# A change to a kernel

A Trainium2 kernel in raw Bass. Each change is traced through the code before it is run; then its result is given, and at the end why.

## The inputs

From the reference program:

~~~python
kernel_name = 'mk_xattn_ffn_d1_seqx_r4_1e96a1'
~~~

The reference program's inputs, by name, type and shape:

~~~text
x: float32 [4, 512, 256]
ctx_1024: float32 [4, 512, 256]
L0_xattn_Wq: float32 [256, 256]
L0_xattn_Wk: float32 [256, 256]
L0_xattn_Wv: float32 [256, 256]
L0_ffn_router_w: float32 [256, 64]
L0_ffn_router_b: float32 [64]
L0_ffn_w1: float32 [64, 256, 64]
L0_ffn_b1: float32 [64, 64]
L0_ffn_w2: float32 [64, 64, 256]
L0_ffn_b2: float32 [64, 256]
L0_ffn_sw1: float32 [2, 256, 512]
L0_ffn_sb1: float32 [2, 512]
L0_ffn_sw2: float32 [2, 512, 256]
L0_ffn_sb2: float32 [2, 256]
~~~

## The kernel

This version passes the check below. Parts that the changes do not touch are left out, as marked.

~~~python
from contextlib import ExitStack
import numpy as np
import concourse.bass as bass
from concourse import mybir
F32 = mybir.dt.float32
F32R = mybir.dt.float32r
ALU = mybir.AluOpType
ACT = mybir.ActivationFunctionType
AX_X = mybir.AxisListType.X
P = 128
GAMMA, THETA, SCALE_BASE, EPS = 0.96875, 10000.0, 512.0, 1e-5
TOP = 8
def build(nc, x, ctxT, wqkv, router_w, router_b, w_ffn, b1T, b2, sb2T, ident, table_q, table_k, decay, out):
    _, BT, D = x.shape
    B, _, KT, L = ctxT.shape
    E = router_w.shape[2]
    CHUNKS = w_ffn.shape[0]
    TURNS = CHUNKS // 2
    ROUTED = E // 2
    H = P // 2
    LT = L // P
    T = B * L
    HALF = T // 2
    BLK = 512
    NBLK = HALF // BLK
    HT = HALF // P
    assert 2 * E == P and D == 256 and KT == 2 and L == BLK and NBLK == 2 and BT == B * LT
    cw_dram = nc.dram_tensor("cw_by_expert", [E, T], F32, kind="Internal").ap()
    with ExitStack() as st:
        def sb(name, shape, dt=F32):
            return st.enter_context(nc.sbuf_tensor(name, shape, dt))
        def sem(name):
            return st.enter_context(nc.semaphore(name))
        ps = [st.enter_context(nc.psum_tensor(f"ps{i}", [P, 2, BLK], F32)) for i in range(4)]
        x_sb = sb("x_sb", [P, BT, D])
        xn_hi = sb("xn_hi", [P, KT, T], F32R)
        xn_lo = sb("xn_lo", [P, KT, T], F32R)
        id_sb = sb("id_sb", [P, P])
        cT = sb("cT", [P, 2, KT, L])
        tabq_sb = sb("tabq_sb", [P, 2, L])
        tabk_sb = sb("tabk_sb", [P, 2, L])
# ... lines 42 to 49 left out
        xn2 = sb("xn2", [P, LT, D])
# ... lines 51 to 56 left out
        rot_q = [outT[:, i, :].rearrange("p (s l) -> p s l", l=L) for i in range(2)]
        rot_k = [cwb[:, i, :].rearrange("p (s l) -> p s l", l=L) for i in range(2)]
        v = sb("v", [P, LT, D])
        SOFF = [sum(L - P * j for j in range(m)) for m in range(LT + 1)]
# ... lines 61 to 66 left out
        rstd = sb("rstd", [P, 2, LT])
        shift = sb("shift", [P, 2, LT])
# ... lines 69 to 98 left out
        s_ident, s_tabq, s_tabk, s_decay = sem("s_ident"), sem("s_tabq"), sem("s_tabk"), sem("s_decay")
        s_w = [sem(f"s_win{i}") for i in range(3)]
        s_rw, s_rb, s_small = sem("s_rw"), sem("s_rb"), sem("s_small")
        s_x = [sem(f"s_xin{b}") for b in range(B)]
        s_ctx = [sem(f"s_ctxin{b}") for b in range(B)]
        s_whi, s_wlo, s_rwhi, s_rwlo = sem("s_whi"), sem("s_wlo"), sem("s_rwhi"), sem("s_rwlo")
        s_mh, s_sb2s = sem("s_mh"), sem("s_sb2s")
        s_b2hi, s_b2hilo = sem("s_b2hi"), sem("s_b2hilo")
        s_st1, s_mv1, s_ve1, s_rs1, s_sh1, s_xn = (
            sem("s_st1"), sem("s_mv1"), sem("s_ve1"), sem("s_rs1"), sem("s_sh1"), sem("s_xn"))
        s_pxT, s_xThi, s_xTlo = sem("s_pxT"), sem("s_xThi"), sem("s_xTlo")
        s_cThi, s_cTlo = sem("s_cThi"), sem("s_cTlo")
        s_pq, s_pk, s_pv = sem("s_pq"), sem("s_pk"), sem("s_pv")
        s_rotq, s_rotk, s_q, s_k, s_v = sem("s_rotq"), sem("s_rotk"), sem("s_q"), sem("s_k"), sem("s_v")
        s_ps, s_sc = sem("s_ps"), sem("s_sc")
        s_po, s_x2 = sem("s_po"), sem("s_x2")
        s_st2, s_mv2, s_ve2, s_rs2, s_sh2, s_xn2 = (
            sem("s_st2"), sem("s_mv2"), sem("s_ve2"), sem("s_rs2"), sem("s_sh2"), sem("s_xn2"))
        s_px2T, s_x2Thi, s_x2Tlo = sem("s_px2T"), sem("s_x2Thi"), sem("s_x2Tlo")
        s_lgp = sem("s_lgp")
        s_plg, s_lg, s_lmax, s_lsh, s_ex = sem("s_plg"), sem("s_lg"), sem("s_lmax"), sem("s_lsh"), sem("s_ex")
        s_top, s_rest, s_sel, s_tsum, s_rsum, s_cw = (
            sem("s_top"), sem("s_rest"), sem("s_sel"), sem("s_tsum"), sem("s_rsum"), sem("s_cw"))
        s_pcw, s_cwT, s_cwhi, s_cwlo = sem("s_pcw"), sem("s_cwT"), sem("s_cwhi"), sem("s_cwlo")
        s_cwout = [sem(f"s_cwout{b}") for b in range(B)]
# ... lines 124 to 132 left out
        def f32(ap):
            return ap.bitcast(F32)
        def three(pe, dst, l_hi, l_lo, r_hi, r_lo, first, last):
            pe.matmul(dst, l_hi, r_lo, start=first, stop=False)
            pe.matmul(dst, l_lo, r_hi, start=False, stop=False)
            return pe.matmul(dst, l_hi, r_hi, start=False, stop=last)
        def score_ps(m):
            n = L - m * P
            return ps[0][:, m, 0:n] if m < 2 else ps[1][:, 0, (m - 2) * 2 * P:(m - 2) * 2 * P + n]
# ... lines 142 to 150 left out
        @block.sync
        def _(sp):
            def load_x(b):
                sp.dma_start(x_sb[:, b * LT:(b + 1) * LT, :], x[:, b * LT:(b + 1) * LT, :]).then_inc(s_x[b], 16)
            def load_w(i):
                sp.dma_start(w_raw[:, i], wqkv[:, i]).then_inc(s_w[i], 16)
            load_w(1)
            sp.dma_start(cT[:, 0], ctxT[0]).then_inc(s_ctx[0], 16)
            load_x(0)
            load_w(2)
            sp.dma_start(id_sb[:], ident).then_inc(s_ident, 16)
            sp.dma_start(tabk_sb[:], table_k).then_inc(s_tabk, 16)
            load_x(1)
            load_w(0)
            sp.dma_start(tabq_sb[:], table_q).then_inc(s_tabq, 16)
            sp.dma_start(cT[:, 1], ctxT[1]).then_inc(s_ctx[1], 16)
            sp.dma_start(decay_sb[:], decay).then_inc(s_decay, 16)
            sp.dma_start(rw_raw[:], router_w).then_inc(s_rw, 16)
            sp.dma_start(rb_sb[:], router_b.partition_broadcast(P)).then_inc(s_rb, 16)
            for i in range(NBLK):
                sp.dma_start(b1_sb[:, i], b1T).then_inc(s_small, 16)
            sp.dma_start(sb2_sb[:], sb2T).then_inc(s_small, 16)
            for i in range(2):
                sp.dma_start(b2_raw[i * E:(i + 1) * E, :], b2).then_inc(s_small, 16)
            for b in range(2, B):
                load_x(b)
                sp.wait_ge(s_cTlo, b - 1)
                sp.dma_start(cT[:, b % 2], ctxT[b]).then_inc(s_ctx[b], 16)
            def load_w1(c, slot):
                sp.dma_start(w1_raw[:, slot], w_ffn[bass.ds(c, 1), :, 0:KT * P]
                             .rearrange("o p (k h) -> p (o k) h", k=KT)).then_inc(s_w1in[slot], 16)
            def step(half, i, first, shared):
                for slot in range(2):
                    c = i * 2 + slot
                    g = c + half * CHUNKS
                    ahead = (c + 1) % CHUNKS if isinstance(c, int) else c + 1
                    if not (half and isinstance(c, int) and c == CHUNKS - 1):
                        if not (half == 0 and first and slot == 0):
                            sp.wait_ge(s_w1lo, g)
                        load_w1(ahead, 1 - slot)
                    if not (first and half == 0):
                        sp.wait_ge(s_w2lo, g - 1)
                    sp.dma_start(w2_raw[:, slot], w_ffn[bass.ds(c, 1), :, KT * P:]
                                 .rearrange("o p n -> p (o n)")).then_inc(s_w2in[slot], 16)
                    if shared:
                        continue
                    if first and slot == 0:
                        for b in range(half * NBLK, (half + 1) * NBLK):
                            sp.wait_ge(s_cwout[b], 16)
                        if half == 0:
                            sp.wait_ge(s_k, B)
                    if not (first and half == 0):
                        sp.wait_ge(s_hcw, NBLK * (c + half * ROUTED - 1))
                    for e in range(2):
                        sp.dma_start(cwb[e * H:(e + 1) * H, slot, :],
                                     cw_dram[bass.ds(c * 2 + e, 1), half * HALF:(half + 1) * HALF]
                                     .broadcast_to([H, HALF])).then_inc(s_cwb[slot], 16)
# ... lines 208 to 210 left out
            for n in range(NBLK, 2 * NBLK):
                sp.wait_ge(s_y, n + 1)
                rows = slice(n * LT, (n + 1) * LT)
                sp.dma_start(out[:, rows], x_sb[:, rows]).then_inc(s_store[1], 16)
            sp.wait_ge(s_store[1], 16 * NBLK)
        @block.tensor
        def _(pe):
            def transpose_x(b, dst):
                pe.wait_ge(s_xn, b + 1)
                for k in range(KT):
                    for t in range(LT):
                        last = pe.transpose(dst[:, k, t * P:(t + 1) * P], xn[:, t, k * P:(k + 1) * P], id_sb[:])
                last.then_inc(s_pxT, 1)
            def project(which, dst, src_hi, src_lo, done):
                for par in range(2):
                    for k in range(KT):
                        cols = slice(par * P, (par + 1) * P)
                        last = three(pe, dst[:, par, :], w_hi[:, which, k, cols], w_lo[:, which, k, cols],
                                     src_hi[:, k, :], src_lo[:, k, :], k == 0, k == KT - 1)
                last.then_inc(done, 1)
            def project_q(b):
                pe.wait_ge(s_xTlo, b + 1)
                if b >= 1:
                    pe.wait_ge(s_sc, 2 * b - 1)
                project(0, ps[0], xT_hi, xT_lo, s_pq)
            def project_k(b):
                pe.wait_ge(s_cTlo, b + 1)
                if b >= 1:
                    pe.wait_ge(s_sc, 2 * b)
                project(1, ps[1], cT_hi, cT_lo, s_pk)
            def project_v(b):
                if b >= 1:
                    pe.wait_ge(s_x2, b)
                for t in range(LT):
                    for k in range(KT):
                        rows = slice(t * P, (t + 1) * P)
                        last = three(pe, ps[3][:, t // 2, (t % 2) * D:(t % 2 + 1) * D], cT_hi[:, k, rows],
                                     cT_lo[:, k, rows], w_hi[:, 2, k, :], w_lo[:, 2, k, :], k == 0, k == KT - 1)
                last.then_inc(s_pv, 1)
            def scores(b, pair):
                for m in (2 * pair, 2 * pair + 1):
                    for par in range(2):
                        last = pe.matmul(score_ps(m), k_[:, par, m * P:(m + 1) * P], q[:, par, m * P:L],
                                         start=par == 0, stop=par == 1)
                last.then_inc(s_ps, 1)
            def attend(b):
                pe.wait_ge(s_sc, 2 * b + 2)
                pe.wait_ge(s_v, b + 1)
                for t in range(LT):
                    for m in range(t + 1):
                        at = SOFF[m] + (t - m) * P
                        last = pe.matmul(ps[3][:, t // 2, (t % 2) * D:(t % 2 + 1) * D], sc[:, at:at + P],
                                         v[:, m, :], start=m == 0, stop=m == t)
                last.then_inc(s_po, 1)
            def transpose_x2(b):
                pe.wait_ge(s_xn2, b + 1)
                if b >= 1:
                    pe.wait_ge(s_lg, b)
                if b == B - 2:
                    pe.wait_ge(s_cwlo, 1)
                for k in range(KT):
                    for t in range(LT):
                        last = pe.transpose(ps[2][:, k, t * P:(t + 1) * P], xn2[:, t, k * P:(k + 1) * P], id_sb[:])
                last.then_inc(s_px2T, 1)
            def logits(b):
                pe.wait_ge(s_x2Tlo, b + 1)
                if b == 0:
                    pe.wait_ge(s_rwlo, 1)
                for t in range(LT):
                    rows = slice(b * L + t * P, b * L + (t + 1) * P)
                    dst = ps[2][:, 0, t * 2 * E:(t + 1) * 2 * E]
                    for k in range(KT):
                        pe.matmul(dst, xn_hi[:, k, rows], rw[:, k].rearrange("p h e -> p (h e)"),
                                  start=k == 0, stop=False)
                        last = pe.matmul(dst[:, 0:E], xn_lo[:, k, rows], rw[:, k, 0, :],
                                         start=False, stop=k == KT - 1)
                last.then_inc(s_plg, 1)
            def transpose_cw(b, dst):
                pe.wait_ge(s_cw, b + 1)
                for t in range(LT):
                    last = pe.transpose(dst[:, t * P:(t + 1) * P], cw[:, b % 2, t], id_sb[:])
                last.then_inc(s_pcw, 1)
            pe.wait_ge(s_wlo, 1)
            project_k(0)
            pe.wait_ge(s_ident, 16)
            transpose_x(0, ps[2])
            pe.wait_ge(s_wlo, 2)
            project_v(0)
            pe.wait_ge(s_wlo, 3)
            project_q(0)
            pe.wait_ge(s_rotk, 1)
            transpose_x(1, ps[1])
            for b in range(B):
                pe.wait_ge(s_q, b + 1)
                pe.wait_ge(s_k, b + 1)
                scores(b, 0)
                pe.wait_ge(s_xTlo, min(b + 2, B))
                scores(b, 1)
                if b == B - 1:
                    transpose_cw(1, ps[1][:, 1, :])
                if b >= 1:
                    transpose_x2(b - 1)
                if b + 1 < B:
                    project_q(b + 1)
                    project_k(b + 1)
                attend(b)
                if b >= 1:
                    logits(b - 1)
                if b == B - 2:
                    transpose_cw(0, ps[2][:, 1, :])
                if b + 2 < B:
                    pe.wait_ge(s_rotk, b + 2)
                    transpose_x(b + 2, ps[1])
                if b + 1 < B:
                    project_v(b + 1)
            def up(half, slot):
# ... lines 327 to 332 left out
            def down_part(slot, g, k, n, end):
                cols = slice(k * P, (k + 1) * P)
                return three(pe, ps[2 + k][:, n, :], w2_hi[:, slot, cols], w2_lo[:, slot, cols],
                             h_hi[:, slot, n, :], h_lo[:, slot, n, :], False, end)
# ... lines 337 to 345 left out
            def bias(half, k):
                for n in range(NBLK):
                    rows = slice(half * HALF + n * BLK, half * HALF + (n + 1) * BLK)
                    dst, cols = ps[2 + k][:, n, :], slice(k * P, (k + 1) * P)
                    pe.matmul(dst, b2_hilo[:, cols], cw_hi[:, rows], start=True, stop=False)
                    pe.matmul(dst, b2_hilo[0:E, cols], cw_lo[:, rows], start=False, stop=False)
# ... lines 352 to 359 left out
                            last = pe.transpose(ps[1 + n][:, t // 2, (t % 2) * D + k * P:(t % 2) * D + (k + 1) * P],
                                                outT[:, k, at:at + P], id_sb[:])
                    last.then_inc(s_pout, 1)
            def first_down():
                transpose_x2(B - 1)
                pe.wait_ge(s_x2, B)
                pe.wait_ge(s_cwlo, B - 2)
                pe.wait_ge(s_b2hilo, 2)
                bias(0, 1)
                pe.wait_ge(s_w2lo, 1)
                pe.wait_ge(s_hlo, 1)
                down_part(0, 0, 1, 0, False)
                logits(B - 1)
                pe.wait_ge(s_hlo, 2)
                down_part(0, 0, 1, 1, False)
                pe.wait_ge(s_lg, B)
                bias(0, 0)
                for n in range(NBLK):
                    last = down_part(0, 0, 0, n, False)
                last.then_inc(s_down, 1)
            def step(half, i, first, shared):
                for slot in range(2):
                    c = i * 2 + slot
                    g = c + half * CHUNKS
                    pe.wait_ge(s_w1lo, g + 1)
                    if not first:
                        pe.wait_ge(s_silu, NBLK * (g - 1))
                    elif half and slot == 0:
                        pe.wait_ge(s_cwhi, B)
                        pe.wait_ge(s_cwlo, B)
                    elif half:
                        pe.wait_ge(s_y, 1)
                    up(half, slot)
                    if first and slot == 0:
                        if half:
                            output(0)
                        continue
                    if first and half == 0:
                        first_down()
                        continue
                    if first:
                        pe.wait_ge(s_y, 2)
                        for k in range(KT):
                            bias(half, k)
                    elif half == 0 and isinstance(c, int) and c == CHUNKS - 1:
                        pe.wait_ge(s_silu, NBLK * g)
                        for j in range(NBLK):
                            transpose_cw(NBLK + j, ps[0][:, j, :])
                    down(1 - slot, g - 1, False)
# ... lines 409 to 413 left out
        def _(act):
            def w_split(i):
                act.wait_ge(s_w[i], 16)
                act.copy(w_hi[:, i], w_raw[:, i]).then_inc(s_whi, 1)
            def ctx_hi(b):
                act.wait_ge(s_ctx[b], 16)
                if b >= 1:
                    act.wait_ge(s_pv, b)
                act.copy(cT_hi[:], cT[:, b % 2]).then_inc(s_cThi, 1)
            def x_hi(b, src):
                act.wait_ge(s_pxT, b + 1)
                if b >= 1:
                    act.wait_ge(s_pq, b)
                act.copy(xT_hi[:], src[:]).then_inc(s_xThi, 1)
            def normalise(b, which, dst, s_shift, s_used, s_done):
                act.wait_ge(s_shift, b + 1)
                if b >= 1:
                    act.wait_ge(s_used, b)
                for t in range(LT):
                    last = act.activation(dst[:, t, :], x_sb[:, b * LT + t, :], ACT.Identity,
                                          bias=shift[:, which, t:t + 1], scale=rstd[:, which, t:t + 1])
                last.then_inc(s_done, 1)
            def v_copy(b):
                act.wait_ge(s_pv, b + 1)
                if b >= 1:
                    act.wait_ge(s_po, b)
                act.copy(v[:], ps[3][:].rearrange("p a (t d) -> p (a t) d", d=D)).then_inc(s_v, 1)
            def x2_hi(b):
                act.wait_ge(s_px2T, b + 1)
                act.copy(xn_hi[:, :, b * L:(b + 1) * L], ps[2][:]).then_inc(s_x2Thi, 1)
            def exps(b):
                act.wait_ge(s_lsh, b + 1)
                if b >= 2:
                    act.wait_ge(s_sel, b - 1)
                act.activation(ex[:, b % 2], lsh[:, b % 2], ACT.Exp).then_inc(s_ex, 1)
            def cw_copy(b, src):
                act.wait_ge(s_pcw, b + 1)
                if b >= 2:
                    act.wait_ge(s_cwout[b - 2], 16)
                act.copy(cwT[:, b % 2], src[0:E, :]).then_inc(s_cwT, 1)
            def cw_split(b, src):
                act.copy(cw_hi[:, b * L:(b + 1) * L], src).then_inc(s_cwhi, 1)
            def w1_split(slot, load):
                act.wait_ge(s_w1in[slot], load * 16)
                act.copy(w1_hi[:, slot], w1_raw[:, slot]).then_inc(s_w1hi, 1)
            def w2_split(slot, load):
                act.wait_ge(s_w2in[slot], load * 16)
                act.copy(w2_hi[:, slot], w2_raw[:, slot]).then_inc(s_w2hi, 1)
            w_split(1)
            ctx_hi(0)
            w_split(2)
            normalise(0, 0, xn, s_sh1, s_pxT, s_xn)
            w_split(0)
            x_hi(0, ps[2])
            normalise(1, 0, xn, s_sh1, s_pxT, s_xn)
            v_copy(0)
            x_hi(1, ps[1])
            ctx_hi(1)
            act.wait_ge(s_rw, 16)
            act.copy(rw[:, :, 0, :], rw_raw[:]).then_inc(s_rwhi, 1)
            act.wait_ge(s_small, 80)
            act.copy(b2_hi[:], b2_raw[:]).then_inc(s_b2hi, 1)
            act.copy(b2_hilo[0:E], b2_raw[0:E]).then_inc(s_b2hilo, 1)
            for b in range(B):
                if b + 2 < B:
                    normalise(b + 2, 0, xn, s_sh1, s_pxT, s_xn)
                if b == B - 1:
                    cw_copy(1, ps[1][:, 1, :])
                    cw_split(1, ps[1][:, 1, :])
                if b >= 1:
                    x2_hi(b - 1)
                if b + 2 < B:
                    x_hi(b + 2, ps[1])
                if b == B - 2:
                    cw_copy(0, ps[2][:, 1, :])
                    cw_split(0, ps[2][:, 1, :])
                if 1 <= b < B - 1:
                    exps(b - 1)
                if b + 1 < B:
                    v_copy(b + 1)
                if b + 2 < B:
                    ctx_hi(b + 2)
                if b == B - 1:
                    act.preload_act_table(ACT.Silu)
                normalise(b, 1, xn2, s_sh2, s_px2T, s_xn2)
                if b == 1:
                    w1_split(0, 1)
                    w1_split(1, 1)
                    w2_split(0, 1)
            def step(half, i, first, shared):
                for slot in range(2):
                    c = i * 2 + slot
                    g = c + half * CHUNKS
                    turn = i + half * TURNS
                    end = half and isinstance(c, int) and i == TURNS - 1
                    for n in range(NBLK):
                        act.wait_ge(s_up, NBLK * g + n + 1)
                        if first and half == 0:
                            act.wait_ge(s_ps, 2 * B)
                        else:
                            act.wait_ge(s_hlo, NBLK * (g - 2) + n + 1)
                        act.activation(h[:, slot, n], ps[slot][:, n, :], ACT.Silu,
                                       bias=b1_sb[:, n, bass.ds(c, 1)]).then_inc(s_silu, 1)
                    if not end:
                        w1_split(slot, turn + 2)
                    if half == 0 and isinstance(c, int) and c == CHUNKS - 1:
                        for j in range(NBLK):
                            cw_copy(NBLK + j, ps[0][:, j, :])
                    for n in range(NBLK):
                        if shared:
                            act.wait_ge(s_silu, NBLK * g + n + 1)
                        else:
                            act.wait_ge(s_hcw, NBLK * (c + half * ROUTED) + n + 1)
                        if not (first and half == 0):
                            act.wait_ge(s_down, g - 1)
                        act.copy(h_hi[:, slot, n], h[:, slot, n]).then_inc(s_hhi, 1)
                    if not (end and slot):
                        if not (first and half == 0 and slot == 0):
                            act.wait_ge(s_down, g)
                        w2_split(1 - slot, turn + 1 + slot)
                    if first and half == 0 and slot == 0:
                        x2_hi(B - 1)
                    if half == 0 and isinstance(i, int) and i == ROUTED // 2 and slot == 0:
                        for b in range(NBLK, B):
                            exps(b)
                        act.preload_act_table(ACT.Silu)
# ... lines 540 to 555 left out
        def _(dve):
            def stats_of(b, which, s_st, s_mv, s_ve, s_shift):
                if b >= 1:
                    dve.wait_ge(s_shift, b)
                for t in range(LT):
                    dve.bn_stats(stats[:, which, t, :], x_sb[:, b * LT + t, :]).then_inc(s_st, 1)
                dve.wait_ge(s_st, LT * (b + 1))
                for t in range(LT):
                    dve.bn_aggr(mv[:, which, t, :], stats[:, which, t, :]).then_inc(s_mv, 1)
                dve.wait_ge(s_mv, LT * (b + 1))
                dve.tensor_scalar(neg_mean[:, which, :], mv[:, which, :, 0], -1.0, None, ALU.mult)
                dve.tensor_scalar(veps[:, which, :], mv[:, which, :, 1], EPS, None, ALU.add).then_inc(s_ve, 1)
            rows_1 = (0, s_st1, s_mv1, s_ve1, s_sh1)
            rows_2 = (1, s_st2, s_mv2, s_ve2, s_sh2)
            def w_rest(i, count):
                dve.wait_ge(s_whi, count)
                dve.tensor_tensor(w_lo[:, i], w_raw[:, i], f32(w_hi[:, i]), ALU.subtract).then_inc(s_wlo, 1)
            def x_lo(b, src):
                dve.wait_ge(s_xThi, b + 1)
                dve.tensor_tensor(xT_lo[:], src[:], f32(xT_hi[:]), ALU.subtract).then_inc(s_xTlo, 1)
            def rotate(b, src, table, rot, s_src, s_used, s_done):
                dve.wait_ge(s_src, b + 1)
                if b >= 1:
                    dve.wait_ge(s_used, b)
                for par in range(2):
                    last = dve.tensor_tensor(rot[par], src[:, par:par + 1, :].broadcast_to([P, 2, L]), table[:],
                                             ALU.mult)
                last.then_inc(s_done, 1)
            def decayed(b, pair):
                dve.wait_ge(s_ps, 2 * b + pair + 1)
                if b >= 1:
                    dve.wait_ge(s_po, b)
                for m in (2 * pair, 2 * pair + 1):
                    last = dve.tensor_tensor(sc[:, SOFF[m]:SOFF[m + 1]], score_ps(m), decay_sb[:, 0:L - m * P], ALU.mult)
                last.then_inc(s_sc, 1)
            def x2_lo(b):
                dve.wait_ge(s_x2Thi, b + 1)
                cols = slice(b * L, (b + 1) * L)
                dve.tensor_tensor(xn_lo[:, :, cols], ps[2][:], f32(xn_hi[:, :, cols]), ALU.subtract).then_inc(s_x2Tlo, 1)
            def route_1(b):
                dve.wait_ge(s_plg, b + 1)
                parts = ps[2][:, 0, :].rearrange("p (t h e) -> p t h e", h=2, e=E)
                dve.tensor_tensor(lg_part[:], parts[:, :, 0, :], rb_sb[:].unsqueeze(1).broadcast_to([P, LT, E]),
                                  ALU.add).then_inc(s_lgp, 1)
                dve.wait_ge(s_lgp, b + 1)
                dve.tensor_tensor(lg[:], parts[:, :, 1, :], lg_part[:], ALU.add).then_inc(s_lg, 1)
                dve.wait_ge(s_lg, b + 1)
                dve.tensor_reduce(lmax[:], lg[:], AX_X, ALU.max).then_inc(s_lmax, 1)
                dve.wait_ge(s_lmax, b + 1)
                dve.tensor_tensor(lsh[:, b % 2], lg[:], lmax[:].unsqueeze(2).broadcast_to([P, LT, E]),
                                  ALU.subtract).then_inc(s_lsh, 1)
            def route_2(b):
                dve.wait_ge(s_ex, b + 1)
                for t in range(LT):
                    dve.max(top[:, t, :], ex[:, b % 2, t, :]).then_inc(s_top, 1)
                dve.wait_ge(s_top, LT * (b + 1))
                for t in range(LT):
                    dve.match_replace(rest[:, t, :], top[:, t, :], ex[:, b % 2, t, :], 0.0).then_inc(s_rest, 1)
                dve.tensor_reduce(tsum[:], top[:], AX_X, ALU.add).then_inc(s_tsum, 1)
                dve.wait_ge(s_rest, LT * (b + 1))
                dve.tensor_tensor(sel[:], ex[:, b % 2], rest[:], ALU.subtract).then_inc(s_sel, 1)
                dve.wait_ge(s_tsum, b + 1)
                dve.reciprocal(rsum[:], tsum[:]).then_inc(s_rsum, 1)
                dve.wait_ge(s_sel, b + 1)
                dve.wait_ge(s_rsum, b + 1)
                if b >= 2:
                    dve.wait_ge(s_pcw, b - 1)
                for i in range(2):
                    last = dve.tensor_tensor(cw[:, b % 2, :, i * E:(i + 1) * E], sel[:],
                                             rsum[:].unsqueeze(2).broadcast_to([P, LT, E]), ALU.mult)
                last.then_inc(s_cw, 1)
            def cw_rest(b, src):
                dve.wait_ge(s_cwhi, b + 1)
                cols = slice(b * L, (b + 1) * L)
                dve.tensor_tensor(cw_lo[:, cols], src[0:E, :], f32(cw_hi[0:E, cols]), ALU.subtract).then_inc(s_cwlo, 1)
            def attended(b):
                dve.wait_ge(s_po, b + 1)
                rows = x_sb[:, b * LT:(b + 1) * LT, :]
                dve.tensor_tensor(rows, ps[3][:].rearrange("p a (t d) -> p (a t) d", d=D), rows, ALU.add).then_inc(s_x2, 1)
            def attended_stats(b):
                dve.wait_ge(s_x2, b + 1)
                stats_of(b, *rows_2)
            def combine_q(b):
                dve.wait_ge(s_rotq, b + 1)
                if b >= 1:
                    dve.wait_ge(s_ps, 2 * b)
                dve.tensor_tensor(q[:, 0, :], rot_q[0][:, 0, :], rot_q[1][:, 1, :], ALU.subtract)
                dve.tensor_tensor(q[:, 1, :], rot_q[0][:, 1, :], rot_q[1][:, 0, :], ALU.add).then_inc(s_q, 1)
            def w1_rest(slot, count):
                dve.wait_ge(s_w1hi, count)
                dve.tensor_tensor(w1_lo[:, slot], w1_raw[:, slot], f32(w1_hi[:, slot]), ALU.subtract).then_inc(s_w1lo, 1)
            def w2_rest(slot, count):
                dve.wait_ge(s_w2hi, count)
                dve.tensor_tensor(w2_lo[:, slot], w2_raw[:, slot], f32(w2_hi[:, slot]), ALU.subtract).then_inc(s_w2lo, 1)
            w_rest(1, 1)
            dve.wait_ge(s_cThi, 1)
            dve.tensor_tensor(cT_lo[:], cT[:, 0], f32(cT_hi[:]), ALU.subtract).then_inc(s_cTlo, 1)
            dve.wait_ge(s_x[0], 16)
            stats_of(0, *rows_1)
            w_rest(2, 2)
            dve.wait_ge(s_tabk, 16)
            dve.wait_ge(s_x[1], 16)
            stats_of(1, *rows_1)
            rotate(0, ps[1], tabk_sb, rot_k, s_pk, s_k, s_rotk)
            w_rest(0, 3)
            x_lo(0, ps[2])
            dve.wait_ge(s_tabq, 16)
            rotate(0, ps[0], tabq_sb, rot_q, s_pq, s_q, s_rotq)
            combine_q(0)
            x_lo(1, ps[1])
            dve.wait_ge(s_rwhi, 1)
            dve.tensor_tensor(rw[:, :, 1, :], rw_raw[:], f32(rw[:, :, 0, :]), ALU.subtract).then_inc(s_rwlo, 1)
            dve.wait_ge(s_small, 80)
            dve.tensor_tensor(sb2s[:], sb2_sb[:, 0, :], sb2_sb[:, 1, :], ALU.add).then_inc(s_sb2s, 1)
            dve.wait_ge(s_b2hi, 1)
            dve.tensor_tensor(b2_hilo[E:2 * E], b2_raw[E:2 * E], f32(b2_hi[E:2 * E]), ALU.subtract).then_inc(s_b2hilo, 1)
            dve.wait_ge(s_decay, 16)
            dve.wait_ge(s_rb, 16)
            for b in range(B):
                if b + 2 < B:
                    dve.wait_ge(s_x[b + 2], 16)
                    stats_of(b + 2, *rows_1)
                decayed(b, 0)
                decayed(b, 1)
                if b == B - 1:
                    cw_rest(1, ps[1][:, 1, :])
                if b >= 1:
                    x2_lo(b - 1)
                if b == B - 2:
                    route_2(0)
                if b + 1 < B:
                    rotate(b + 1, ps[0], tabq_sb, rot_q, s_pq, s_q, s_rotq)
                    combine_q(b + 1)
                    rotate(b + 1, ps[1], tabk_sb, rot_k, s_pk, s_k, s_rotk)
                attended(b)
                if b == B - 1:
                    attended_stats(b)
                if b >= 1:
                    route_1(b - 1)
                if b == B - 2:
                    cw_rest(0, ps[2][:, 1, :])
                if b + 2 < B:
                    x_lo(b + 2, ps[1])
                if b < B - 1:
                    attended_stats(b)
                if b == B - 2:
                    route_2(1)
                if b == B - 2:
                    w1_rest(0, 1)
                    w1_rest(1, 2)
                    w2_rest(0, 1)
            def to_rows(half, n):
                dve.wait_ge(s_pout, NBLK * half + n + 1)
                at = (half * NBLK + n) * LT
                rows = x_sb[:, at:at + LT, :]
                dve.tensor_tensor(rows, ps[1 + n][:].rearrange("p a (t d) -> p (a t) d", d=D), rows,
                                  ALU.add).then_inc(s_y, 1)
            def step(half, i, first, shared):
                for slot in range(2):
                    c = i * 2 + slot
                    g = c + half * CHUNKS
                    end = half and isinstance(c, int) and i == TURNS - 1
                    if not shared:
                        turn = i + half * (ROUTED // 2)
                        dve.wait_ge(s_cwb[slot], turn * 32 + 32)
                        for n in range(NBLK):
                            dve.wait_ge(s_silu, NBLK * g + n + 1)
                            dve.tensor_tensor(h[:, slot, n], h[:, slot, n], cwb[:, slot, n * BLK:(n + 1) * BLK],
                                              ALU.mult).then_inc(s_hcw, 1)
                            if first and half and slot == 0:
                                to_rows(0, n)
                    if not end:
                        w1_rest(slot, g + 3)
                    if first and half == 0 and slot:
                        route_1(B - 1)
                    for n in range(NBLK):
                        dve.wait_ge(s_hhi, NBLK * g + n + 1)
                        dve.tensor_tensor(h_lo[:, slot, n], h[:, slot, n], f32(h_hi[:, slot, n]),
                                          ALU.subtract).then_inc(s_hlo, 1)
                    if not (end and slot):
                        w2_rest(1 - slot, g + 2)
                    if first and half == 0 and slot == 0:
                        x2_lo(B - 1)
                    if half == 0 and isinstance(i, int) and i == ROUTED // 2:
                        route_2(NBLK + slot)
            for half in range(2):
                over_chunks(dve, half, step)
                if half == 0:
                    for j in range(NBLK):
# ... lines 745 to 747 left out
                for n in range(NBLK):
# ... lines 749 to 752 left out
                    dve.tensor_scalar(outT[:, 1, n * BLK:(n + 1) * BLK], ps[3][:, n, :], sb2s[:, 1:2], None,
                                      ALU.add).then_inc(s_outT[1], 1)
            for n in range(NBLK):
                to_rows(1, n)
        @block.gpsimd
        def _(pool):
            pool.memset(minus_half[:], -0.5).then_inc(s_mh, 1)
            pool.wait_ge(s_mh, 1)
            def scale_shift(b, which, s_ve, s_used, s_rs, s_shift):
                pool.wait_ge(s_ve, b + 1)
                if b >= 1:
                    pool.wait_ge(s_used, b)
                pool.tensor_tensor(rstd[:, which, :], veps[:, which, :], minus_half[:], ALU.pow).then_inc(s_rs, 1)
                pool.wait_ge(s_rs, b + 1)
                pool.tensor_tensor(shift[:, which, :], neg_mean[:, which, :], rstd[:, which, :],
                                   ALU.mult).then_inc(s_shift, 1)
            rows_1 = (0, s_ve1, s_xn, s_rs1, s_sh1)
            rows_2 = (1, s_ve2, s_xn2, s_rs2, s_sh2)
            def combine_k(b):
                pool.wait_ge(s_rotk, b + 1)
                if b >= 1:
                    pool.wait_ge(s_ps, 2 * b)
                pool.tensor_tensor(k_[:, 0, :], rot_k[0][:, 0, :], rot_k[1][:, 1, :], ALU.subtract)
                pool.tensor_tensor(k_[:, 1, :], rot_k[0][:, 1, :], rot_k[1][:, 0, :], ALU.add).then_inc(s_k, 1)
            def ctx_lo(b):
                pool.wait_ge(s_cThi, b + 1)
                pool.tensor_tensor(cT_lo[:], cT[:, b % 2], f32(cT_hi[:]), ALU.subtract).then_inc(s_cTlo, 1)
            def cw_store(b):
                pool.wait_ge(s_cwT, b + 1)
                pool.dma_start(cw_dram[:, b * L:(b + 1) * L], cwT[:, b % 2]).then_inc(s_cwout[b], 16)
            scale_shift(0, *rows_1)
            scale_shift(1, *rows_1)
            combine_k(0)
            ctx_lo(1)
            for b in range(B):
                if b + 2 < B:
                    scale_shift(b + 2, *rows_1)
                if b == B - 1:
                    cw_store(1)
                if b + 1 < B:
                    combine_k(b + 1)
                if b == B - 2:
                    cw_store(0)
                scale_shift(b, *rows_2)
                if b + 2 < B:
                    ctx_lo(b + 2)
            cw_store(B - 2)
            cw_store(B - 1)
            for n in range(NBLK):
                pool.wait_ge(s_y, n + 1)
                rows = slice(n * LT, (n + 1) * LT)
                pool.dma_start(out[:, rows], x_sb[:, rows]).then_inc(s_store[0], 16)
            pool.wait_ge(s_store[0], 16 * NBLK)
def shape_constants(L, D):
    f = np.float32
    half = D // 2
# ... lines 809 to 815 left out
    rot_q = np.stack([(cos * scale).T, (sin * scale).T], axis=1)
    rot_k = np.stack([(cos * inverse).T, (sin * inverse).T], axis=1)
# ... lines 818 to 821 left out
def laid_out(inputs):
    a = {k: np.asarray(v) for k, v in inputs.items()}
    x, ctx = a["x"], a["ctx_1024"]
    B, L, D = x.shape
    KT, LT = D // P, L // P
    E, _, H = a["L0_ffn_w1"].shape
    ES, _, HS = a["L0_ffn_sw1"].shape
    PAIR, CS = P // H, HS // P
    def rows_by_kt(w):
        return w.reshape(KT, P, w.shape[1]).transpose(1, 0, 2)
    def even_odd(w):
        return np.concatenate([w[:, 0::2], w[:, 1::2]], axis=1)
# ... lines 834 to 850 left out
_NAMES = ["x", "ctxT", "wqkv", "router_w", "router_b", "w_ffn", "b1T", "b2", "sb2T",
          "ident", "rot_q", "rot_k", "decay"]
def kernel(**inputs):
    import concourse.bacc as bacc
    from concourse.bass_utils import run_bass_kernel_spmd
    B, L, D = inputs["x"].shape
# ... lines 857 to 860 left out
    for name in _NAMES:
        a = np.ascontiguousarray(laid[name])
        arrays[f"in_{name}"] = a
        args.append(nc.dram_tensor(f"in_{name}", a.shape, mybir.dt.from_np(a.dtype), kind="ExternalInput").ap())
    out = nc.dram_tensor("out_rows", (P, B * L // P, D), F32, kind="ExternalOutput").ap()
# ... lines 866 to 869 left out
~~~

## The check

Each version is built for the chip and then run in the instruction-level simulator with its race detector on. The run must end, and the outputs must be finite and agree with the reference within bounds. A version can fail by a data race, a semaphore race, a deadlock, NaN or inf, wrong values, a read of memory that it has not written, or a refusal by the build. The simulator fills memory that was never written with NaN and refuses most reads of bytes that still belong to an earlier tile.

## Change 1, to the kernel above

~~~diff
--- before.py
+++ after.py
@@ -109,11 +109,13 @@
         s_pxT, s_xThi, s_xTlo = sem("s_pxT"), sem("s_xThi"), sem("s_xTlo")
         s_cThi, s_cTlo = sem("s_cThi"), sem("s_cTlo")
         s_pq, s_pk, s_pv = sem("s_pq"), sem("s_pk"), sem("s_pv")
-        s_rotq, s_rotk, s_q, s_k, s_v = sem("s_rotq"), sem("s_rotk"), sem("s_q"), sem("s_k"), sem("s_v")
+        s_rotq, s_rotk, s_k, s_v = sem("s_rotq"), sem("s_rotk"), sem("s_k"), sem("s_v")
+        s_q0, s_q = sem("s_q0"), sem("s_q")
         s_ps, s_sc = sem("s_ps"), sem("s_sc")
         s_po, s_x2 = sem("s_po"), sem("s_x2")
         s_st2, s_mv2, s_ve2, s_rs2, s_sh2, s_xn2 = (
             sem("s_st2"), sem("s_mv2"), sem("s_ve2"), sem("s_rs2"), sem("s_sh2"), sem("s_xn2"))
+        s_xn2_last = sem("s_xn2_last")
         s_px2T, s_x2Thi, s_x2Tlo = sem("s_px2T"), sem("s_x2Thi"), sem("s_x2Tlo")
         s_lgp = sem("s_lgp")
         s_plg, s_lg, s_lmax, s_lsh, s_ex = sem("s_plg"), sem("s_lg"), sem("s_lmax"), sem("s_lsh"), sem("s_ex")
@@ -154,15 +156,15 @@
                 sp.dma_start(x_sb[:, b * LT:(b + 1) * LT, :], x[:, b * LT:(b + 1) * LT, :]).then_inc(s_x[b], 16)
             def load_w(i):
                 sp.dma_start(w_raw[:, i], wqkv[:, i]).then_inc(s_w[i], 16)
+            load_x(0)
             load_w(1)
             sp.dma_start(cT[:, 0], ctxT[0]).then_inc(s_ctx[0], 16)
-            load_x(0)
+            load_w(0)
+            sp.dma_start(id_sb[:], ident).then_inc(s_ident, 16)
             load_w(2)
-            sp.dma_start(id_sb[:], ident).then_inc(s_ident, 16)
             sp.dma_start(tabk_sb[:], table_k).then_inc(s_tabk, 16)
+            sp.dma_start(tabq_sb[:], table_q).then_inc(s_tabq, 16)
             load_x(1)
-            load_w(0)
-            sp.dma_start(tabq_sb[:], table_q).then_inc(s_tabq, 16)
             sp.dma_start(cT[:, 1], ctxT[1]).then_inc(s_ctx[1], 16)
             sp.dma_start(decay_sb[:], decay).then_inc(s_decay, 16)
             sp.dma_start(rw_raw[:], router_w).then_inc(s_rw, 16)
@@ -263,11 +265,14 @@
                                          v[:, m, :], start=m == 0, stop=m == t)
                 last.then_inc(s_po, 1)
             def transpose_x2(b):
-                pe.wait_ge(s_xn2, b + 1)
+                if b < B - 1:
+                    pe.wait_ge(s_xn2, b + 1)
+                else:
+                    pe.wait_ge(s_xn2_last, 1)
                 if b >= 1:
                     pe.wait_ge(s_lg, b)
-                if b == B - 2:
-                    pe.wait_ge(s_cwlo, 1)
+                if b >= 2:
+                    pe.wait_ge(s_cwlo, b - 1)
                 for k in range(KT):
                     for t in range(LT):
                         last = pe.transpose(ps[2][:, k, t * P:(t + 1) * P], xn2[:, t, k * P:(k + 1) * P], id_sb[:])
@@ -290,34 +295,37 @@
                 for t in range(LT):
                     last = pe.transpose(dst[:, t * P:(t + 1) * P], cw[:, b % 2, t], id_sb[:])
                 last.then_inc(s_pcw, 1)
+            pe.wait_ge(s_ident, 16)
+            transpose_x(0, ps[2])
             pe.wait_ge(s_wlo, 1)
             project_k(0)
-            pe.wait_ge(s_ident, 16)
-            transpose_x(0, ps[2])
             pe.wait_ge(s_wlo, 2)
+            project_q(0)
+            pe.wait_ge(s_wlo, 3)
             project_v(0)
-            pe.wait_ge(s_wlo, 3)
-            project_q(0)
             pe.wait_ge(s_rotk, 1)
             transpose_x(1, ps[1])
             for b in range(B):
-                pe.wait_ge(s_q, b + 1)
+                if b == 0:
+                    pe.wait_ge(s_q0, 1)
+                else:
+                    pe.wait_ge(s_q, b)
                 pe.wait_ge(s_k, b + 1)
                 scores(b, 0)
                 pe.wait_ge(s_xTlo, min(b + 2, B))
                 scores(b, 1)
-                if b == B - 1:
-                    transpose_cw(1, ps[1][:, 1, :])
+                if b + 1 < B:
+                    project_q(b + 1)
                 if b >= 1:
                     transpose_x2(b - 1)
                 if b + 1 < B:
-                    project_q(b + 1)
                     project_k(b + 1)
                 attend(b)
+                if b >= 2:
+                    pe.wait_ge(s_x2Tlo, b)
+                    transpose_cw(b - 2, ps[2][:, 1, :])
                 if b >= 1:
                     logits(b - 1)
-                if b == B - 2:
-                    transpose_cw(0, ps[2][:, 1, :])
                 if b + 2 < B:
                     pe.wait_ge(s_rotk, b + 2)
                     transpose_x(b + 2, ps[1])
@@ -363,7 +371,6 @@
             def first_down():
                 transpose_x2(B - 1)
                 pe.wait_ge(s_x2, B)
-                pe.wait_ge(s_cwlo, B - 2)
                 pe.wait_ge(s_b2hilo, 2)
                 bias(0, 1)
                 pe.wait_ge(s_w2lo, 1)
@@ -461,9 +468,9 @@
                 act.copy(w2_hi[:, slot], w2_raw[:, slot]).then_inc(s_w2hi, 1)
             w_split(1)
             ctx_hi(0)
-            w_split(2)
             normalise(0, 0, xn, s_sh1, s_pxT, s_xn)
             w_split(0)
+            w_split(2)
             x_hi(0, ps[2])
             normalise(1, 0, xn, s_sh1, s_pxT, s_xn)
             v_copy(0)
@@ -477,16 +484,17 @@
             for b in range(B):
                 if b + 2 < B:
                     normalise(b + 2, 0, xn, s_sh1, s_pxT, s_xn)
-                if b == B - 1:
-                    cw_copy(1, ps[1][:, 1, :])
-                    cw_split(1, ps[1][:, 1, :])
                 if b >= 1:
                     x2_hi(b - 1)
+                if b == 1:
+                    w1_split(0, 1)
+                    w1_split(1, 1)
+                    w2_split(0, 1)
+                if b >= 2:
+                    cw_copy(b - 2, ps[2][:, 1, :])
+                    cw_split(b - 2, ps[2][:, 1, :])
                 if b + 2 < B:
                     x_hi(b + 2, ps[1])
-                if b == B - 2:
-                    cw_copy(0, ps[2][:, 1, :])
-                    cw_split(0, ps[2][:, 1, :])
                 if 1 <= b < B - 1:
                     exps(b - 1)
                 if b + 1 < B:
@@ -495,11 +503,8 @@
                     ctx_hi(b + 2)
                 if b == B - 1:
                     act.preload_act_table(ACT.Silu)
-                normalise(b, 1, xn2, s_sh2, s_px2T, s_xn2)
-                if b == 1:
-                    w1_split(0, 1)
-                    w1_split(1, 1)
-                    w2_split(0, 1)
+                if b < B - 1:
+                    normalise(b, 1, xn2, s_sh2, s_px2T, s_xn2)
             def step(half, i, first, shared):
                 for slot in range(2):
                     c = i * 2 + slot
@@ -573,14 +578,21 @@
             def x_lo(b, src):
                 dve.wait_ge(s_xThi, b + 1)
                 dve.tensor_tensor(xT_lo[:], src[:], f32(xT_hi[:]), ALU.subtract).then_inc(s_xTlo, 1)
-            def rotate(b, src, table, rot, s_src, s_used, s_done):
-                dve.wait_ge(s_src, b + 1)
-                if b >= 1:
-                    dve.wait_ge(s_used, b)
+            def rotate(src, table, rot, s_done):
                 for par in range(2):
                     last = dve.tensor_tensor(rot[par], src[:, par:par + 1, :].broadcast_to([P, 2, L]), table[:],
                                              ALU.mult)
                 last.then_inc(s_done, 1)
+            def rotate_q(b):
+                dve.wait_ge(s_pq, b + 1)
+                if b >= 2:
+                    dve.wait_ge(s_q, b - 1)
+                rotate(ps[0], tabq_sb, rot_q, s_rotq)
+            def rotate_k(b):
+                dve.wait_ge(s_pk, b + 1)
+                if b >= 1:
+                    dve.wait_ge(s_k, b)
+                rotate(ps[1], tabk_sb, rot_k, s_rotk)
             def decayed(b, pair):
                 dve.wait_ge(s_ps, 2 * b + pair + 1)
                 if b >= 1:
@@ -592,13 +604,14 @@
                 dve.wait_ge(s_x2Thi, b + 1)
                 cols = slice(b * L, (b + 1) * L)
                 dve.tensor_tensor(xn_lo[:, :, cols], ps[2][:], f32(xn_hi[:, :, cols]), ALU.subtract).then_inc(s_x2Tlo, 1)
-            def route_1(b):
+            def route_0(b):
                 dve.wait_ge(s_plg, b + 1)
                 parts = ps[2][:, 0, :].rearrange("p (t h e) -> p t h e", h=2, e=E)
                 dve.tensor_tensor(lg_part[:], parts[:, :, 0, :], rb_sb[:].unsqueeze(1).broadcast_to([P, LT, E]),
                                   ALU.add).then_inc(s_lgp, 1)
                 dve.wait_ge(s_lgp, b + 1)
                 dve.tensor_tensor(lg[:], parts[:, :, 1, :], lg_part[:], ALU.add).then_inc(s_lg, 1)
+            def route_1(b):
                 dve.wait_ge(s_lg, b + 1)
                 dve.tensor_reduce(lmax[:], lg[:], AX_X, ALU.max).then_inc(s_lmax, 1)
                 dve.wait_ge(s_lmax, b + 1)
@@ -635,33 +648,38 @@
             def attended_stats(b):
                 dve.wait_ge(s_x2, b + 1)
                 stats_of(b, *rows_2)
-            def combine_q(b):
-                dve.wait_ge(s_rotq, b + 1)
-                if b >= 1:
-                    dve.wait_ge(s_ps, 2 * b)
+            def combine_q0():
+                dve.wait_ge(s_rotq, 1)
                 dve.tensor_tensor(q[:, 0, :], rot_q[0][:, 0, :], rot_q[1][:, 1, :], ALU.subtract)
-                dve.tensor_tensor(q[:, 1, :], rot_q[0][:, 1, :], rot_q[1][:, 0, :], ALU.add).then_inc(s_q, 1)
+                dve.tensor_tensor(q[:, 1, :], rot_q[0][:, 1, :], rot_q[1][:, 0, :], ALU.add).then_inc(s_q0, 1)
+            def normalise_last():
+                dve.wait_ge(s_sh2, B)
+                dve.wait_ge(s_px2T, B - 1)
+                for t in range(LT):
+                    last = dve.tensor_scalar(xn2[:, t, :], x_sb[:, (B - 1) * LT + t, :], rstd[:, 1, t:t + 1],
+                                             shift[:, 1, t:t + 1], ALU.mult, ALU.add)
+                last.then_inc(s_xn2_last, 1)
             def w1_rest(slot, count):
                 dve.wait_ge(s_w1hi, count)
                 dve.tensor_tensor(w1_lo[:, slot], w1_raw[:, slot], f32(w1_hi[:, slot]), ALU.subtract).then_inc(s_w1lo, 1)
             def w2_rest(slot, count):
                 dve.wait_ge(s_w2hi, count)
                 dve.tensor_tensor(w2_lo[:, slot], w2_raw[:, slot], f32(w2_hi[:, slot]), ALU.subtract).then_inc(s_w2lo, 1)
+            dve.wait_ge(s_x[0], 16)
+            stats_of(0, *rows_1)
             w_rest(1, 1)
             dve.wait_ge(s_cThi, 1)
             dve.tensor_tensor(cT_lo[:], cT[:, 0], f32(cT_hi[:]), ALU.subtract).then_inc(s_cTlo, 1)
-            dve.wait_ge(s_x[0], 16)
-            stats_of(0, *rows_1)
-            w_rest(2, 2)
-            dve.wait_ge(s_tabk, 16)
+            w_rest(0, 2)
+            w_rest(2, 3)
+            x_lo(0, ps[2])
             dve.wait_ge(s_x[1], 16)
             stats_of(1, *rows_1)
-            rotate(0, ps[1], tabk_sb, rot_k, s_pk, s_k, s_rotk)
-            w_rest(0, 3)
-            x_lo(0, ps[2])
+            dve.wait_ge(s_tabk, 16)
+            rotate_k(0)
             dve.wait_ge(s_tabq, 16)
-            rotate(0, ps[0], tabq_sb, rot_q, s_pq, s_q, s_rotq)
-            combine_q(0)
+            rotate_q(0)
+            combine_q0()
             x_lo(1, ps[1])
             dve.wait_ge(s_rwhi, 1)
             dve.tensor_tensor(rw[:, :, 1, :], rw_raw[:], f32(rw[:, :, 0, :]), ALU.subtract).then_inc(s_rwlo, 1)
@@ -677,33 +695,33 @@
                     stats_of(b + 2, *rows_1)
                 decayed(b, 0)
                 decayed(b, 1)
-                if b == B - 1:
-                    cw_rest(1, ps[1][:, 1, :])
+                if b >= 2:
+                    route_2(b - 2)
+                if b + 1 < B:
+                    rotate_q(b + 1)
                 if b >= 1:
                     x2_lo(b - 1)
-                if b == B - 2:
-                    route_2(0)
                 if b + 1 < B:
-                    rotate(b + 1, ps[0], tabq_sb, rot_q, s_pq, s_q, s_rotq)
-                    combine_q(b + 1)
-                    rotate(b + 1, ps[1], tabk_sb, rot_k, s_pk, s_k, s_rotk)
+                    rotate_k(b + 1)
+                if b == 1:
+                    w1_rest(0, 1)
+                    w1_rest(1, 2)
+                    w2_rest(0, 1)
                 attended(b)
                 if b == B - 1:
                     attended_stats(b)
-                if b >= 1:
-                    route_1(b - 1)
-                if b == B - 2:
-                    cw_rest(0, ps[2][:, 1, :])
-                if b + 2 < B:
-                    x_lo(b + 2, ps[1])
+                if b >= 2:
+                    cw_rest(b - 2, ps[2][:, 1, :])
+                if b >= 1:
+                    route_0(b - 1)
                 if b < B - 1:
+                    if b >= 1:
+                        route_1(b - 1)
+                    if b + 2 < B:
+                        x_lo(b + 2, ps[1])
                     attended_stats(b)
-                if b == B - 2:
-                    route_2(1)
-                if b == B - 2:
-                    w1_rest(0, 1)
-                    w1_rest(1, 2)
-                    w2_rest(0, 1)
+            normalise_last()
+            route_1(B - 2)
             def to_rows(half, n):
                 dve.wait_ge(s_pout, NBLK * half + n + 1)
                 at = (half * NBLK + n) * LT
@@ -727,15 +745,16 @@
                     if not end:
                         w1_rest(slot, g + 3)
                     if first and half == 0 and slot:
+                        route_0(B - 1)
                         route_1(B - 1)
                     for n in range(NBLK):
                         dve.wait_ge(s_hhi, NBLK * g + n + 1)
                         dve.tensor_tensor(h_lo[:, slot, n], h[:, slot, n], f32(h_hi[:, slot, n]),
                                           ALU.subtract).then_inc(s_hlo, 1)
+                        if first and half == 0 and slot == 0 and n == 0:
+                            x2_lo(B - 1)
                     if not (end and slot):
                         w2_rest(1 - slot, g + 2)
-                    if first and half == 0 and slot == 0:
-                        x2_lo(B - 1)
                     if half == 0 and isinstance(i, int) and i == ROUTED // 2:
                         route_2(NBLK + slot)
             for half in range(2):
@@ -768,6 +787,11 @@
                                    ALU.mult).then_inc(s_shift, 1)
             rows_1 = (0, s_ve1, s_xn, s_rs1, s_sh1)
             rows_2 = (1, s_ve2, s_xn2, s_rs2, s_sh2)
+            def combine_q(b):
+                pool.wait_ge(s_rotq, b + 1)
+                pool.wait_ge(s_ps, 2 * b)
+                pool.tensor_tensor(q[:, 0, :], rot_q[0][:, 0, :], rot_q[1][:, 1, :], ALU.subtract)
+                pool.tensor_tensor(q[:, 1, :], rot_q[0][:, 1, :], rot_q[1][:, 0, :], ALU.add).then_inc(s_q, 1)
             def combine_k(b):
                 pool.wait_ge(s_rotk, b + 1)
                 if b >= 1:
@@ -787,12 +811,11 @@
             for b in range(B):
                 if b + 2 < B:
                     scale_shift(b + 2, *rows_1)
-                if b == B - 1:
-                    cw_store(1)
                 if b + 1 < B:
+                    combine_q(b + 1)
                     combine_k(b + 1)
-                if b == B - 2:
-                    cw_store(0)
+                if b >= 2:
+                    cw_store(b - 2)
                 scale_shift(b, *rows_2)
                 if b + 2 < B:
                     ctx_lo(b + 2)
~~~

### Trace

1. Hunks in order.
   - Semaphores: `s_q` is split into `s_q0` and `s_q`; `s_xn2_last` is new.
   - SP: load order changes.
   - PE `transpose_x2`: new waits `s_xn2_last` and `s_cwlo`.
   - PE prologue: order becomes transpose, k, q, v. PE loop: `project_q` moves earlier, and `transpose_cw(b - 2)` goes to ps[2] bank 1. `first_down` loses a `s_cwlo` wait.
   - ACT: w_split order 1, 0, 2; cw copies come from ps[2] at b >= 2; the FFN splits move earlier; `normalise(3, 1)` is dropped.
   - DVE: `rotate_q`/`rotate_k`, `combine_q0`, `route_0`/`route_1` split, `normalise_last`, new loop order, `x2_lo(B - 1)` between two h_lo parts.
   - Pool: `combine_q(b)` is added; `cw_store(b - 2)`.

2. Sizes. HALF = T/2 = 1024 and L = 512, so T = 2048 and B = 4. The condition b >= 2 therefore covers b = 2, 3 only, handling cw blocks 0 and 1. Two more semaphores stay below the 256 on the core, of which some are reserved. No SBUF buffer is added.

3. Weight counts. ACT splits 1, 0, 2, so `s_whi` = 1, 2, 3 name those weights. DVE has `w_rest(1, 1)`, `w_rest(0, 2)`, `w_rest(2, 3)`. PE waits 1 for k, 2 for q, 3 for v. All agree.

4. Does the prologue hang? transpose_x(0) needs `s_ident` and `s_xn` 1, from DVE stats, Pool and ACT, none of which needs PE. project_k(0) needs `s_cTlo` 1, before x_lo(0) on DVE. project_q(0) needs `s_xTlo` 1, from x_lo(0) after `w_rest(2, 3)`, whose split ACT does before x_hi(0). normalise(1) waits `s_pxT` 1 and `s_sh1` 2; stats_of(1) follows x_lo(0). rotate_k(0) needs `s_pk` 1. No cycle. ctx_hi(1) waits `s_pv` 1; PE runs k before v in program order, so cT_hi has no earlier PE reader left.

5. The q path. combine_q0 gives `s_q0` = 1, on which scores(0, 0) waits. Pool combine_q(1) waits `s_rotq` 2 and `s_ps` 2, so scores(0) has finished reading q; it gives `s_q` = 1, and PE at b = 1 waits 1. At b = 3 it waits 3, from combine_q(3). Counts agree.
   - Can rotate_q(1) overwrite rot_q under combine_q0, having lost its old `s_q` wait? decayed(0, 0) waits `s_ps` 1 beforehand, and scores(0, 0) waited `s_q0` 1, so the reads are finished.
   - rotate_q(2) waits `s_q` 1 and rotate_q(3) waits 2, closing against the Pool reads.
   - Pool operands are all SBUF (rot_q lies in outT, q), as GPSIMD requires, and each core works on its own partitions. The two combine halves share no output, so the warning about consecutive Pool instructions in the Trainium skill's GPSIMD page is not met here: their inputs come from DVE behind `s_rotq`.

6. project_q moved up. It writes both banks of ps[0] after `s_sc` >= 2(b+1) - 1 = 2b + 1, i.e. decayed(b, 0) complete. decayed(b, 1) reads ps[1] bank 0, another tile. xT is ready by `s_xTlo` b + 2. The next scores wait for `s_q`, behind rotate_q's read of ps[0]. Closed.

7. ps[2]. At b = 2: transpose_x2(1) fills both banks; x2_hi(1) and x2_lo(1) read; PE waits `s_x2Tlo` 2, then transpose_cw(0) writes bank 1 and logits(1) writes bank 0. ACT reads bank 1 for cw_copy/cw_split, DVE cw_rest(0) after `s_cwhi` 1. DVE and ACT do not read bank 1 together, since ACT is strict FIFO. Bank 0 against bank 1 is no collision by the PSUM page of the Trainium skill.
   - At b = 3, transpose_x2(2) waits `s_lg` 2 and `s_cwlo` 1: both banks free. In first_down, transpose_x2(3) waits `s_lg` 3 and `s_cwlo` 2. That same wait covers the removed one before bias, which reads cw_hi/cw_lo blocks 0 and 1.

8. Deadlock run, b = 1. PE: scores(1), project_q(2), transpose_x2(0) (`s_xn2` 1), project_k(2), attend(1), logits(0), transpose_x(3), project_v(2). DVE: rotate_q(2), x2_lo(0), rotate_k(2), w1_rest, w2_rest, attended(1), route_0(0), route_1(0), x_lo(3), stats. ACT: normalise(3), x2_hi(0), w1/w2 splits, x_hi(3), exps(0), v_copy(2), ctx_hi(3), normalise(1, 1). The splits precede everything that waits for DVE's later work. Their DMAs: SP waits only `s_cTlo` 2 before the FFN loads, and w1 slot 1 and w2 slot 0 are issued before the `s_cwout` wait. The initial w1 slot 0 load is in the lines left out. Closed as far as printed.

9. b = 2. DVE route_2(0) needs `s_ex` 1 from ACT at b = 1. transpose_cw(0) needs `s_cw` 1, already on its way. cw_copy(0) precedes exps(1), which needs route_1(1), which follows cw_rest(0): a chain. Pool: combine_q(3), combine_k(3), cw_store(0), scale_shift(2). stats come after cw_rest(0), so Pool is not circular.

10. b = 3. route_2(1) needs `s_ex` 2, from ACT at b = 2. attended_stats(3) waits `s_sh2` 3. cw_store(1) needs cw_copy(1), after x2_lo(2); scale_shift(3) then waits `s_ve2` 4 and `s_xn2` 3, both supplied. normalise_last waits `s_sh2` 4 and `s_px2T` 3, so xn2 is free; PE waits `s_xn2_last`. Its operands are fp32 SBUF tiles with [P, 1] scalars, allowed on VectorE, computing x*rstd + shift as before. Its x_sb rows were written by attended(3), and `s_x2` 4 was waited on.

11. Routing buffers. lsh slot 0 is rewritten by route_1(2) after route_2(0) waited `s_ex` 1; slot 1 by route_1(3) after `s_ex` 2. lg: route_0(3) comes after route_1(2) in DVE order, and waits `s_lgp` 4 before it writes lg. route_2(2) rewrites cw slot 0 after `s_pcw` 1. exps(2) and exps(3) wait `s_sel` 1 and 2. cwT slot reuse waits `s_cwout`. Closed.

12. x2_lo(3) between h_lo n = 0 and 1. It waits `s_x2Thi` 4; ACT's x2_hi(3) follows both h_hi copies and w2_split(1, 1), none needing `s_hlo` 2. PE issues transpose_x2(3) before `s_hlo` 1, and logits(3) before `s_hlo` 2, matching the DVE order. `s_lg` 4 comes from route_0(3) in slot 1, before bias(0, 0). No cycle.

13. Left out: `down`, `output`, `over_chunks`, and some buffer declarations, so an alias of w1_lo or w2_lo, now written earlier, cannot be ruled out. No printed line shows one.

14. Forecast: a pass. The riskiest new access is Pool's write of q and read of rot_q, closed by `pool.wait_ge(s_ps, 2 * b)` and by `dve.wait_ge(s_q, b - 1)`; next is ps[2] bank 1, closed by `pe.wait_ge(s_cwlo, b - 1)`.

Verdict before the run: it passes the check (chance of passing: 87 in 100).

### Result

The version passed the check.

## Why change 1 passed

A near version deadlocked:

~~~text
DeadlockException: Deadlock detected!
simulate(): machine quiescent with 50 timeline(s) still parked — deadlock:
  core 0 I-1690: parked on SemWait { wait: SyncWait { sync_type: semaphore, id: 164, ant_name: Some("s_lsh"), wait_mode: sem_ge_imm, wait_value: Some(1), wait_reg: None }, receive_overhead_ns: 8 }
  core 0 I-2508: parked on SemWait { wait: SyncWait { sync_type: semaphore, id: 186, ant_name: Some("s_w1hi"), wait_mode: sem_ge_imm, wait_value: Some(1), wait_reg: None }, receive_overhead_ns: 7 }
[cut]
~~~

From that version to this one (the hunks that bear on the fault; 3 others are left out):

~~~diff
--- before.py
+++ after.py
@@ -487,4 +487,8 @@
                 if b >= 1:
                     x2_hi(b - 1)
+                if b == 1:
+                    w1_split(0, 1)
+                    w1_split(1, 1)
+                    w2_split(0, 1)
                 if b >= 2:
                     cw_copy(b - 2, ps[2][:, 1, :])
@@ -502,8 +506,4 @@
                 if b < B - 1:
                     normalise(b, 1, xn2, s_sh2, s_px2T, s_xn2)
-                if b == 1:
-                    w1_split(0, 1)
-                    w1_split(1, 1)
-                    w2_split(0, 1)
             def step(half, i, first, shared):
                 for slot in range(2):
~~~

The change moves DVE's `w1_rest(0, 1)`, `w1_rest(1, 2)` and `w2_rest(0, 1)` from b = 2 to b = 1, before `attended(1)` and `route_1(0)`. Each waits for an ACT split, so ACT must reach its splits without needing anything DVE issues later. In this version `w1_split(0, 1)` follows `x2_hi(b - 1)` directly at b = 1. Ahead of it stand only `normalise(3, 0, ...)` and `x2_hi(0)`, fed by `stats_of(3, *rows_1)`, by Pool and by PE work that does not need `w1_rest`.

The near version kept the three splits at the end of ACT's trip, after `exps(b - 1)` and `normalise(b, 1, ...)`. There `exps(0)` waits `s_lsh` 1, which `route_1(0)` gives. DVE issues `route_1(0)` after `w1_rest(0, 1)`, which waits `s_w1hi` 1, and that increment lies behind `exps(0)` on ACT. The message shows these two waits: I-1690 on `s_lsh` 1 is likely `exps(0)`, and I-2508 on `s_w1hi` 1 likely `w1_rest(0, 1)`. The rule, from the code and the message, is that each in-order engine must issue the producer before any wait that depends on its consumer. The `rotate` rewrite keeps the waits of `rotate_k`; `rotate_q` loses its `s_q` wait at b = 1 and waits `s_q` b - 1 from b = 2, which step 5 closes, and neither bears on this fault.

On a chip. No chip run of this version is shown, and a pass in the simulator leaves that open.

The trace in hindsight. The forecast was right. Step 8 decided it: "The splits precede everything that waits for DVE's later work" is exactly what the near version breaks. Recounted: B = 4; `s_q` reaches 3 for b = 3; `transpose_x2(3)` waits `s_lg` 3 and `s_cwlo` 2. Step 14 ranks Pool's use of q and rot_q as riskiest; that is sound and its lines close it, but the near run shows the ACT split order as the place that did break. Step 8's initial w1 slot 0 load and step 13's aliases rested on left-out lines; the pass settles both for the simulator only.

To carry over. When a consumer moves earlier in one engine's program, list what its producer's engine must issue before the producer, and check that none of those waits is met only after the moved consumer.
